# A change to a kernel

A Trainium2 kernel in raw Bass. Each change is traced through the code before it is run; then its result is given, and at the end why.

## The inputs

From the reference program:

~~~python
kernel_name = 'mk_decoder_postln_d1_seqx_r4_22a964'
~~~

The reference program's inputs, by name, type and shape:

~~~text
x: float32 [32, 256, 256]
ctx_1024: float32 [32, 120, 256]
L0_attn_latent_w: float32 [256, 72]
L0_attn_latent_b: float32 [72]
L0_attn_Wd_w: float32 [16, 256, 72]
L0_attn_Wd_b: float32 [16, 72]
L0_attn_out_w: float32 [1152, 256]
L0_attn_out_b: float32 [256]
L0_xattn_Wq: float32 [256, 16, 64]
L0_xattn_Wk: float32 [256, 16, 64]
L0_xattn_Wv: float32 [256, 16, 64]
L0_xattn_Wo: float32 [16, 64, 256]
L0_ffn_gate_w: float32 [16, 256]
L0_ffn_Wg: float32 [16, 512, 256]
L0_ffn_Wu: float32 [16, 512, 256]
L0_ffn_Wd: float32 [16, 256, 512]
L0_ffn_Ws_g: float32 [512, 256]
L0_ffn_Ws_u: float32 [512, 256]
L0_ffn_Ws_d: float32 [256, 512]
~~~

## The kernel

This version passes the check below. Parts that the changes do not touch are left out, as marked.

~~~python
from collections import namedtuple
from contextlib import ExitStack
import numpy as np
import concourse.bass as bass
from concourse import mybir
F32 = mybir.dt.float32
F32R = mybir.dt.float32r
U32 = mybir.dt.uint32
ALU = mybir.AluOpType
ACT = mybir.ActivationFunctionType
AXIS = mybir.AxisListType
P = 128
B, T, C = 32, 256, 256
H, L = 16, 72
S, DH = 120, 64
E, F = 16, 512
CAP = int(T * 2.0 / E)
KC = C // P
TT = T // P
NP = H // 2
SEQS = 4
BODY = SEQS * NP
BODIES = B // SEQS
RING = 4
# ... lines 25 to 27 left out
REST = 2 * L - P
AT = 96
# ... lines 30 to 37 left out
def need(eng, sem, count):
    if not isinstance(count, int) or count > 0:
        if isinstance(sem, Later):
            eng.wait_ge(sem.own, sem.base + count)
        else:
            eng.wait_ge(sem, count)
# ... lines 44 to 47 left out
def upto(J, g, per=1, more=0):
    return J * (BODY * per) + (per * (g + 1) + more)
def upto_seq(J, b, per=1, more=0):
    return J * (SEQS * per) + (per * (b + 1) + more)
def upto_pair(J, pr, per=1, more=0):
    return J * (SEQS // 2 * per) + (per * (pr + 1) + more)
def upto_two(J, b, per=1, more=0):
# ... lines 55 to 63 left out
def over_bodies(eng, body, first, end, after, begin=0):
    for J in range(begin, first):
# ... lines 66 to 69 left out
    for J in range(end, after):
# ... lines 71 to 75 left out
def two(pe, out, stat_hi, stat_lo, mov_hi, mov_lo, start, stop):
    pe.matmul(out, stat_hi, mov_hi, start=start, stop=False, skip_group_check=True)
    rows = slice(0, AT + REST)
# ... lines 79 to 95 left out
def f32(ap):
    return ap.bitcast(F32)
# ... lines 98 to 108 left out
def upto_slot(J, g, per=1, more=0):
    return J * (SA_BODY * per) + (per * (g + 1) + more)
def upto_group(J, c, per=1, more=0):
    return J * (SA_GROUPS * per) + (per * (c + 1) + more)
def upto_row(J, c, i, per=1, more=0):
    return J * (2 * SA_GROUPS * per) + (per * (2 * c + i + 1) + more)
def upto_tile(J, t, per=1, more=0):
    return J * (SA_GROUPS * QT * per) + (per * (t + 1) + more)
def upto_quad(J, g, per=1):
# ... lines 118 to 163 left out
def self_attention(nc, al, bank, ident, cross, d):
# ... lines 165 to 198 left out
    Q, SC, TR, PV, O = bank[0], bank[1:3], bank[3:5], bank[5], bank[6:8]
# ... lines 200 to 224 left out
    q_mm, qhi_done, qlo_done = al.sem("q_mm"), al.sem("qhi_done"), al.sem("qlo_done")
# ... lines 226 to 249 left out
    READ, STATS, RSTD, X1 = (LAST + OL + 1, LAST + OL + 2), (GROUP + 14, 2 * GROUP + 2), (GROUP + 15, 2 * GROUP + 3), (2 * GROUP + 2, 2 * GROUP + 5)
# ... lines 251 to 260 left out
        at = J * SA_BODY + m - STAGE_FROM - behind if isinstance(J, int) else -1
# ... lines 262 to 271 left out
    def sync(sp):
# ... lines 273 to 330 left out
        def slot(J, m):
# ... lines 332 to 368 left out
            if slot_exists(J, g) and packed(g) and g % QUAD == 1:
# ... lines 370 to 372 left out
                for to, rows, frm in ((y_lo[L:AT, y:y + 2, 1], slice(0, GAP), y_lo), (y_lo[L:AT, n:n + 2, 0], slice(GAP, 2 * GAP), y_lo),
                                      (y_lo[P - REST:P, n:n + 2, 0], slice(0, REST), y_hi), (y_lo[L:AT, n:n + 2, 1], slice(2 * GAP, L), y_lo)):
                    at = r if frm is y_hi else y
                    sp.dma_start(f32(to), f32(frm[rows, at:at + 2, 0])).then_inc(y_in, 16)
# ... lines 377 to 395 left out
    def gpsimd(pool):
# ... lines 397 to 414 left out
        def split_x(J, c, i):
            need(pool, xhi_done, upto_row(J, c, i))
            pool.tensor_tensor(x_lo[:, c % 2, :, i], xT_raw[:, :, i], f32(x_hi[:, c % 2, :, i]), ALU.subtract).then_inc(xlo_done, 1)
        def slot(J, m):
# ... lines 419 to 440 left out
            if u == KV_MM and group_exists(J, c):
# ... lines 442 to 445 left out
                pool.tensor_tensor(kvT_b[AT:AT + REST, c], kvT[0:REST], f32(kvT_b[0:REST, c]), ALU.subtract).then_inc(kvTb_done, 1)
# ... lines 447 to 449 left out
            for c, i in due(J, m, x1_at(J, m)):
                need(pool, x1_out[i], upto_group(J, c - 1, 16))
                need_alone(pool, rstd_done, upto_row(J, c, i), spare_pool)
                for t in range(TT):
                    pool.tensor_scalar(x1[:, i, t], res[:, i, t], meanvar[:, i, t, 0:1], rstd[:, i, t:t + 1],
                                       ALU.subtract, ALU.mult).then_inc(x1_done, 1)
# ... lines 456 to 468 left out
    def tensor(pe):
# ... lines 470 to 497 left out
        def slot(J, m):
            g = m - SL
            if slot_exists(J, g):
# ... lines 501 to 511 left out
                for hh in range(2):
                    need(pe, s_read, upto_slot(J, g - 1, 4, 2 * hh - 2))
                    for t in range(TT):
                        tk, keys = slice(t * P, t * P + P), slice(0, (t + 1) * P)
# ... lines 516 to 575 left out
            if slot_exists(J, g):
# ... lines 577 to 589 left out
                for part, n, a, hh in parts:
# ... lines 591 to 593 left out
                    rows = slice(0, AT + REST if a == 1 and (hh != 0 or not packed(g)) else P)
# ... lines 595 to 601 left out
    def scalar(act):
        def split_weight(k):
            name, n = SPLITS[k]
            if name == "lw":
                act.wait_ge(lw_in, 16)
                act.activation(lw_hi[:], lw_raw[:], ACT.Copy).then_inc(w_hi, 1)
            elif name == "wh":
                act.wait_ge(wh_in[n], 16)
                act.activation(wh_hi[:, :, wh_part(n)], wh_raw[:, :, wh_part(n)], ACT.Copy).then_inc(w_hi, 1)
            else:
                act.wait_ge(wd_in[n], 16)
                act.activation(wd_hi[:, :, wd_part(n)], wd_raw[:, :, wd_part(n)], ACT.Copy).then_inc(w_hi, 1)
        def split_ow(p):
            part, raw = ow_pair(p)
            act.wait_ge(ow_in[p % OW_RING], 32 * (p // OW_RING + 1))
            act.activation(part, raw, ACT.Copy).then_inc(owhi_done, 1)
        def split_x(J, c, i):
            need(act, xT_in, upto_group(J, c, 32))
            need(act, q_mm, upto_tile(J, (c - 1) * QT - 1))
            act.activation(x_hi[:, c % 2, :, i], xT_raw[:, :, i], ACT.Copy).then_inc(xhi_done, 1)
# ... lines 622 to 628 left out
        def slot(J, m):
# ... lines 630 to 650 left out
            if slot_exists(J, g):
# ... lines 652 to 658 left out
                act.activation(y_hi[:, r].rearrange("l h t -> l (h t)"), PV[:], ACT.Copy).then_inc(yhi_done, 1)
            g = m - TL
            if slot_exists(J, g):
                r = g % 2
                for hh in range(2):
# ... lines 664 to 666 left out
                    act.activation(pT_hi[:, r, hh], TR[hh][:, 0:3 * P], ACT.Copy).then_inc(pThi_done, 1)
            if u == KV_TR and group_exists(J, c):
                need(act, kv_tr, upto_group(J, c))
                need(act, pv_mm, upto_slot(J, (c - 1) * GROUP - 1))
                act.activation(kv_hi[:, c].rearrange("p i t l -> p (i t l)"), kv_bank(J, c)[:], ACT.Copy).then_inc(kvhi_done, 1)
# ... lines 672 to 689 left out
            for k, n, j in staged(J, m, 0):
# ... lines 691 to 693 left out
                act.activation(cross.st_hi[:], cross.st_raw[:, k % 2], ACT.Copy, scale=scale_of(n)).then_inc(sthi_done.own, 1)
        return slot
    def vector(dve):
        def split_weight(k):
# ... lines 698 to 701 left out
            dve.tensor_tensor(lo[:, :, cols], raw[:, :, cols], f32(hi[:, :, cols]), ALU.subtract).then_inc(w_lo, 1)
# ... lines 703 to 709 left out
        def split_first_x(i):
            dve.wait_ge(xhi_done, i + 1)
            dve.tensor_tensor(x_lo[:, 0, :, i], xT_raw[:, :, i], f32(x_hi[:, 0, :, i]), ALU.subtract).then_inc(xlo_done, 1)
        dve.sem_inc(qlo_done, DIRECT // 2)
# ... lines 714 to 718 left out
        def slot(J, m):
# ... lines 720 to 742 left out
            for h, r, hh in heads_at(J, m):
                dve.wait_ge(const, CONST)
                dve.wait_ge(head_hi, h + 1)
                dve.scalar_tensor_tensor(out=q[0:L, r, hh, 1].rearrange("p i t -> p (i t)"), in0=HEAD[h][0:L], scalar=hbias[0:L, h:h + 1],
                                         in1=f32(q[0:L, r, hh, 0].rearrange("p i t -> p (i t)")),
                                         op0=ALU.add, op1=ALU.subtract).then_inc(head_lo, 1)
            t = tile_at(J, m)
            if t is not None and group_exists(J, c):
                j = t % QT
                need(dve, qhi_done, upto_tile(J, t))
                dve.scalar_tensor_tensor(out=q_tile[:, t % 2, 1].rearrange("p i t -> p (i t)"), in0=Q[:], scalar=qbias[:, j:j + 1],
                                         in1=f32(q_tile[:, t % 2, 0].rearrange("p i t -> p (i t)")),
                                         op0=ALU.add, op1=ALU.subtract).then_inc(qlo_done, 1)
# ... lines 756 to 760 left out
            if slot_exists(J, g):
# ... lines 762 to 764 left out
                dve.tensor_tensor(y_lo[low, y_at(J, g)].rearrange("l h t -> l (h t)"), PV[low, :],
                                  f32(y_hi[low, r].rearrange("l h t -> l (h t)")), ALU.subtract).then_inc(ylo_done, 1)
            g = m - TL
            if slot_exists(J, g):
                r = g % 2
                for hh in range(2):
                    need(dve, pThi_done, upto_slot(J, g, 2, hh - 1))
                    dve.tensor_tensor(pT_lo[:, r, hh], TR[hh][:, 0:3 * P], f32(pT_hi[:, r, hh]),
                                      ALU.subtract).then_inc(pTlo_done, 1)
            if u == KV_TR and group_exists(J, c):
                need(dve, kvhi_done, upto_group(J, c))
                dve.tensor_tensor(kv_lo[:, c].rearrange("p i t l -> p (i t l)"), kv_bank(J, c)[:],
                                  f32(kv_hi[:, c].rearrange("p i t l -> p (i t l)")), ALU.subtract).then_inc(kv_done, 1)
# ... lines 778 to 798 left out
            for k, n, j in staged(J, m, 1):
                need(dve, sthi_done, k + 1)
                dve.scalar_tensor_tensor(out=cross.st_lo[:], in0=cross.st_raw[:, k % 2], scalar=scale_of(n),
                                         in1=f32(cross.st_hi[:]), op0=ALU.mult, op1=ALU.subtract).then_inc(stlo_done.own, 1)
# ... lines 803 to 811 left out
def cross_attention(nc, al, bank, ident, weight_of, token_of, first, cross, d):
# ... lines 813 to 818 left out
    q_hi, q_lo = al.split("q", [P, RING, T])
    v_hi, v_lo = al.split("v", [S, 2, NP, 3 * DH])
    k_hi, k_lo = al.split("k", [P, 2, NP, 2 * S])
    prob = al.sb("prob", [P, RING, TT, 2, S])
# ... lines 823 to 825 left out
    pT_hi, pT_lo = al.split("pT", [S, RING, 2, T])
# ... lines 827 to 830 left out
    first_token = al.sb("first_token", [CAP, SEQS, BODIES])
    logits_T = al.sb("logits_T", [2 * E, T])
    logits = al.sb("logits", [P, SEQS, TT, E])
    best, rows_total, rows_inverse = al.sb("best", [P, SEQS * TT]), al.sb("rows_total", [P, SEQS * TT]), al.sb("rows_inverse", [P, SEQS * TT])
    ex = al.sb("ex", [P, SEQS * TT, E])
    score = al.sb("score", [P, TT, SEQS * E])
    left = al.sb("left", [SEQS * E, T])
    value, index = al.sb("value", [SEQS * E, CAP]), al.sb("index", [SEQS * E, CAP], U32)
    index_f = al.sb("index_f", [SEQS * E, CAP])
    x_res, res = al.sb("x_res", [P, TT, C]), al.sb("res", [P, TT, C])
    stats, meanvar = al.sb("stats", [P, TT, 6]), al.sb("meanvar", [P, TT, 2])
    var_eps, rstd = al.sb("var_eps", [P, TT]), al.sb("rstd", [P, TT])
    x2 = al.sb("x2", [P, 2, TT, C])
    x2T = al.sb("x2T", [P, 2, KC, T], F32R)
    XT, M, QK, SC, TR, CX, O = *bank[0:3], bank[3:5], *bank[5:8]
    def qk_bank(J, g):
        return M if isinstance(J, int) and J == 0 and g in BESIDE else QK
    def qk_before(J, g):
        return 2 if isinstance(J, int) and J == 0 and g < NP - 1 else 1
    def values_at(J, m):
        if isinstance(J, int) and J == 0 and m < NP:
            return {1: ((0, 0),), V1_LATE: ((0, 1),)}.get(m, ())
        return ((m // NP, m % NP - 1),) if m % NP in (1, 2) and seq_exists(J, m // NP) else ()
    def v_bank(J, b, n):
        return SC[1] if isinstance(J, int) and J == 0 and b == 0 and n else M
    SCORES_T, VALUE_T, INDEX_T = XT[0:SEQS * E, 0:T], XT[0:CAP, SEQS * E:2 * SEQS * E], XT[0:CAP, 0:SEQS * E]
    GATE_T, LOGITS = M[0:2 * E, 0:T], M[:, T:T + TT * 2 * E]
# ... lines 858 to 861 left out
    x_tr, xThi_done, xTlo_done = al.sem("x_tr"), al.sem("xThi_done"), al.sem("xTlo_done")
    v_mm, vhi_done, vlo_done = al.sem("v_mm"), al.sem("vhi_done"), al.sem("vlo_done")
    k_mm, khi_done, klo_done = al.sem("k_mm"), al.sem("khi_done"), al.sem("klo_done")
    q_mm, qhi_done, qlo_done = al.sem("q_mm"), al.sem("qhi_done"), al.sem("qlo_done")
# ... lines 866 to 871 left out
    x2_tr, x2Thi_done, x2Tlo_done = al.sem("x2_tr"), al.sem("x2Thi_done"), al.sem("x2Tlo_done")
    g_mm, gT_done, g_tr, g_done = al.sem("g_mm"), al.sem("gT_done"), al.sem("g_tr"), al.sem("g_done")
# ... lines 874 to 878 left out
    NORM, X2T, GATE = 18, 20, 21
# ... lines 880 to 893 left out
    def sync(sp):
        def slot(J, m):
# ... lines 896 to 902 left out
            if m % NP == 0:
# ... lines 904 to 911 left out
                if i % 2 == 0 and seq_exists(J, i) and not (isinstance(J, int) and J == 0 and i == 0):
                    need(sp, clo_done, upto_pair(J, pr - 1))
                    for k in range(2):
                        sp.dma_start(cT_raw[:, :, k], d["ctxT"][J * SEQS + (i + k)].rearrange("(k p) s -> p k s", p=P)).then_inc(c_in, 16)
                if seq_exists(J, i) and not (isinstance(J, int) and J == 0 and i < 2):
                    need(sp, x_tr, upto_seq(J, i - 2))
                    sp.dma_start(x_raw[:, i % 2], d["x1"][J * SEQS + i].rearrange("(t p) c -> p t c", p=P)).then_inc(x_in[i % 2], 16)
                if seq_exists(J, i - 2):
                    need(sp, o_read, upto_seq(J, i - 3))
                    sp.dma_start(x_res[:], d["x1"][J * SEQS + (i - 2)].rearrange("(t p) c -> p t c", p=P)).then_inc(res_in, 16)
                if seq_exists(J, i - 3):
                    k = (i - 3) % 2
                    need(sp, x2_done, upto_seq(J, i - 3))
                    for to in ("x2", "acc"):
                        sp.dma_start(d[to][J * SEQS + (i - 3)].rearrange("(t p) c -> p t c", p=P), x2[:, k]).then_inc(x2_out[k], 16)
                    need_alone(sp, x2Tlo_done, upto_seq(J, i - 3), spare_sp)
                    sp.dma_start(d["x2T"][J * SEQS + (i - 3)], f32(x2T[:].rearrange("p h k t -> p (h k t)"))).then_inc(x2T_out, 16)
        return slot
    def gpsimd(pool):
# ... lines 931 to 947 left out
        def slot(J, m):
# ... lines 949 to 951 left out
            if step_exists(J, g):
                r = g % RING
                need_alone(pool, inv_done, upto(J, g), spare_pool)
                for t in range(TT):
                    for hh in range(2):
                        n = 2 * t + hh
                        ins = pool.tensor_scalar(prob[:, r, t, hh], prob[:, r, t, hh], inverse[:, r, n:n + 1], 1.0,
                                                 ALU.mult, ALU.mult)
                ins.then_inc(p_done, 1)
# ... lines 961 to 963 left out
            if isinstance(J, int) and J == BODIES and m in X0_IN:
                if m == X0_IN[0]:
# ... lines 966 to 968 left out
                    for i in range(2):
                        pool.wait_ge(x2_out[i], 32 * (SEQS * TILES // 2))
# ... lines 971 to 973 left out
            if isinstance(J, int) and J == BODIES and m == W1_LO:
                pool.wait_ge(x2_done, B)
                for n in range(4):
                    at = slice(n * 512, n * 512 + 512)
                    pool.wait_ge(first.hi_done, HI_COUNT[1, n // 2])
                    pool.tensor_tensor(first.next_lo[:, at], first.next_raw[:, at], f32(first.next_hi[:, at]),
                                       ALU.subtract).then_inc(first.pool_lo, 1)
        return slot
    def tensor(pe):
        first_use = {1: ((cross.wv_in, 32),), QL: ((cross.wkq_in, 64),), QL + 1: ((vlo_done, 1),), SL: ((const, 5),),
                     SL + 1: ((vlo_done, 2),), CL: ((const, 7), (cross.o_read, B)), OL: ((cross.wo_in, 32),), SL + NP: ((const, 11),),
                     CL + NP: ((const, 13),), GATE: ((gate_done, 1),)}
        def slot(J, m):
            if isinstance(J, int) and J == 0 and m in first_use:
                for sem, count in first_use[m]:
                    pe.wait_ge(sem, count)
            u = group_at(J, m, SCORES)
            if u is not None:
                need(pe, x2Tlo_done, at_most(upto_seq(J, (m - X2T) // NP), B))
                need_alone(pe, score_done, J + (u + 1), spare_pe)
                for t in range(TT):
                    mm = pe.transpose(SCORES_T[:, t * P:t * P + P], score[:, t], ident[:])
                mm.then_inc(s_tr, 1)
            u = group_at(J, m, COLS)
            if u is not None:
                need(pe, x2Tlo_done, at_most(upto_seq(J, (m - X2T) // NP), B))
                need(pe, xTlo_done, at_most(upto_seq(J, m // NP), B))
                need_alone(pe, as_float, J + (u + 1), spare_pe)
                pe.transpose(VALUE_T, value[:], ident[0:SEQS * E, 0:SEQS * E])
                pe.transpose(INDEX_T, index_f[:], ident[0:SEQS * E, 0:SEQS * E]).then_inc(iv_tr, 1)
            for b, n in values_at(J, m):
                need(pe, clo_done, upto_pair(J, b // 2))
                if v_bank(J, b, n) is M:
                    need(pe, vlo_done, upto_seq(J, b, 2, n - 2))
                if isinstance(J, int) and J == 0 and b == 1:
                    pe.wait_ge(qlo_done, BESIDE[-1] + 1)
                    pe.wait_ge(klo_done, BESIDE[-1] + 1)
                need(pe, g_done, upto_seq(J, b - 3))
                for k in range(KC):
                    half_n = slice(n * 512, n * 512 + 512)
                    mm = three(pe, v_bank(J, b, n)[0:S, :], cT_hi[:, k, b % 2], cT_lo[:, k, b % 2], w["wv"][0][:, k, half_n],
                               w["wv"][1][:, k, half_n], k == 0, k == KC - 1)
                mm.then_inc(v_mm, 1)
            g = m - SL
            if step_exists(J, g):
                r, b, p = g % RING, (g // NP) % 2, g % NP
                need(pe, qlo_done, upto(J, g))
                if b == 0:
                    need(pe, klo_done, upto_pair(J, g // (2 * NP), NP, p + 1 - NP))
                need(pe, exp_done, upto(J, g - 2, 4))
                for t in range(TT):
                    tk = slice(t * P, t * P + P)
                    mm = three(pe, SC[g % 2][:, t * 2 * S:(t + 1) * 2 * S], q_hi[:, r, tk], q_lo[:, r, tk], k_hi[:, b, p],
                               k_lo[:, b, p], True, True)
                mm.then_inc(s_mm, 1)
            if m % NP == 0 and seq_exists(J, m // NP):
                b = m // NP
                need(pe, x_in[b % 2], upto_pair(J, b // 2, 16))
                need(pe, x2Tlo_done, upto_seq(J, b - 3))
                need(pe, xTlo_done, upto_seq(J, b - 1))
                if group_at(J, m, SCORES + 2) is not None:
                    need(pe, left_done, (J + group_at(J, m, SCORES + 2)) * ROUNDS + 1)
                if group_at(J, m, COLS + 2) is not None:
                    need(pe, col_done, J + (group_at(J, m, COLS + 2) + 1))
                for k in range(KC):
                    for t in range(TT):
                        mm = pe.transpose(XT[:, k * T + t * P:k * T + t * P + P], x_raw[:, b % 2, t, k * P:k * P + P], ident[:])
                mm.then_inc(x_tr, 1)
            g = m - QL
            if step_exists(J, g):
                b, p = (g // NP) % 2, g % NP
                if p == 0:
                    need(pe, xTlo_done, upto_seq(J, g // NP))
                need(pe, qlo_done, upto(J, g - qk_before(J, g)))
                Q, K = qk_bank(J, g)[:, 0:T], qk_bank(J, g)[:, T:T + 2 * S]
                ws = slice(p * P, p * P + P)
                if b == 1 and p == 0:
                    need(pe, klo_done, upto_pair(J, g // (2 * NP), NP))
                if b == 0:
                    need(pe, clo_done, upto_pair(J, g // (2 * NP)))
                    need(pe, klo_done, upto_pair(J, g // (2 * NP), NP, p + 1 - qk_before(J, g) - NP))
                    for k in range(KC):
                        mm = three(pe, K, w["wk"][0][:, k, ws], w["wk"][1][:, k, ws],
                                   cT_hi[:, k].rearrange("p b s -> p (b s)"), cT_lo[:, k].rearrange("p b s -> p (b s)"),
                                   k == 0, k == KC - 1)
                    mm.then_inc(k_mm, 1)
                for k in range(KC):
                    mm = three(pe, Q, w["wq"][0][:, k, ws], w["wq"][1][:, k, ws], xT_hi[:, b, k], xT_lo[:, b, k],
                               k == 0, k == KC - 1)
                mm.then_inc(q_mm, 1)
            g = m - CL
            if step_exists(J, g):
                r, b, p = g % RING, (g // NP) % 2, g % NP
                if p == 0:
                    need(pe, vlo_done, upto_seq(J, g // NP, 2))
                need(pe, pTlo_done, upto(J, g))
                need(pe, cxlo_done, upto(J, g - 1))
                for hh in range(2):
                    win = slice(hh * DH, hh * DH + 2 * DH)
                    mm = three(pe, CX[:, 0:T], v_hi[:, b, p, win], v_lo[:, b, p, win], pT_hi[:, r, hh], pT_lo[:, r, hh],
# ... lines 1074 to 1076 left out
            if step_exists(J, g):
                r = g % RING
                need(pe, p_done, upto(J, g))
                need(pe, pTlo_done, upto(J, g - 1))
                for hh in range(2):
                    for t in range(TT):
                        mm = pe.transpose(TR[0:S, hh * T + t * P:hh * T + t * P + P], prob[:, r, t, hh], ident[:])
                mm.then_inc(p_tr, 1)
            if m % NP == X2T % NP and seq_exists(J, (m - X2T) // NP):
                b = (m - X2T) // NP
                need(pe, x2_done, upto_seq(J, b))
                need(pe, xTlo_done, at_most(upto_seq(J, b + 2), B))
                for k in range(KC):
                    for t in range(TT):
                        mm = pe.transpose(XT[:, k * T + t * P:k * T + t * P + P], x2[:, b % 2, t, k * P:k * P + P], ident[:])
                mm.then_inc(x2_tr, 1)
            if m % NP == GATE % NP and seq_exists(J, (m - GATE) // NP):
                b = (m - GATE) // NP
                need(pe, x2Tlo_done, upto_seq(J, b))
                need(pe, vlo_done, at_most(upto_seq(J, b + 2, 2), 2 * B))
                for k in range(KC):
                    both = gate[:, k].rearrange("p h e -> p (h e)")
                    for h in range(2):
                        mm = pe.matmul(GATE_T, both, x2T[:, h, k], start=k == 0 and h == 0, stop=k == KC - 1 and h == 1,
                                       skip_group_check=True)
                mm.then_inc(g_mm, 1)
            if m % NP == (GATE + 1) % NP and seq_exists(J, (m - GATE - 1) // NP):
                need_alone(pe, gT_done, upto_seq(J, (m - GATE - 1) // NP), spare_pe)
                for t in range(TT):
# ... lines 1106 to 1108 left out
            if step_exists(J, g):
                r, p = g % RING, g % NP
                need(pe, cxlo_done, upto(J, g))
                if p == 0:
                    need(pe, o_read, upto_seq(J, g // NP - 1))
# ... lines 1114 to 1119 left out
    def scalar(act):
        def slot(J, m):
            if m % (2 * NP) == 0 and seq_exists(J, m // NP):
# ... lines 1123 to 1126 left out
                act.activation(cT_hi[:], cT_raw[:], ACT.Copy).then_inc(chi_done, 1)
            if m % NP == 0 and seq_exists(J, m // NP):
# ... lines 1129 to 1131 left out
                act.activation(xT_hi[:, b % 2].rearrange("p k t -> p (k t)"), XT[:], ACT.Copy).then_inc(xThi_done, 1)
            if isinstance(J, int) and J == 0 and m == GATE_SPLIT:
                act.wait_ge(gate_in, 16)
                act.activation(gate[:, :, 0], gate_raw[:], ACT.Copy).then_inc(gatehi_done, 1)
            for b, n in values_at(J, m):
                if isinstance(J, int) and J == 0 and m == 1:
                    act.wait_ge(cross.o_mm, B * NP)
                need(act, v_mm, upto_seq(J, b, 2, n - 1))
                if n == 0:
                    need(act, cx_mm, upto(J, (b - 1) * NP - 1))
                for hh in range(2):
                    ins = act.activation(v_hi[:, b % 2, n * NP // 2:(n + 1) * NP // 2, hh * 2 * DH:hh * 2 * DH + DH],
                                         v_bank(J, b, n)[0:S, :].rearrange("s (p h k) -> s p h k", h=2, k=DH)[:, :, hh], ACT.Copy)
                ins.then_inc(vhi_done, 1)
            g = m - QL
            if step_exists(J, g):
                r, b, p = g % RING, (g // NP) % 2, g % NP
                need(act, q_mm, upto(J, g))
                need(act, s_mm, upto(J, g - RING))
                act.activation(q_hi[:, r], qk_bank(J, g)[:, 0:T], ACT.Copy).then_inc(qhi_done, 1)
                if b == 0:
                    need(act, k_mm, upto_pair(J, g // (2 * NP), NP, p + 1 - NP))
                    need(act, s_mm, upto(J, g - NP))
                    for hh in range(2):
                        rows = slice(hh * DH, hh * DH + DH)
                        ins = act.activation(k_hi[rows, :, p, hh * S:hh * S + S],
                                             qk_bank(J, g)[rows, T:T + 2 * S].rearrange("k (b s) -> k b s", b=2), ACT.Copy)
                    ins.then_inc(khi_done, 1)
            g = m - CL
            if step_exists(J, g):
                r = g % RING
                need(act, cx_mm, upto(J, g))
                need(act, o_mm, upto(J, g - RING))
                act.activation(c_hi[:, r], CX[:, 0:T], ACT.Copy).then_inc(cxhi_done, 1)
            g = m - TL
            if step_exists(J, g):
# ... lines 1168 to 1170 left out
                act.activation(pT_hi[:, r].rearrange("s h t -> s (h t)"), TR[0:S, :], ACT.Copy).then_inc(pThi_done, 1)
            if m % NP == X2T % NP and seq_exists(J, (m - X2T) // NP):
                b = (m - X2T) // NP
                need(act, x2_tr, upto_seq(J, b))
                need(act, g_mm, upto_seq(J, b - 1))
                need(act, x2T_out, upto_seq(J, b - 1, 16))
                act.activation(x2T[:, 0].rearrange("p k t -> p (k t)"), XT[:], ACT.Copy).then_inc(x2Thi_done, 1)
            if m % NP == GATE % NP and seq_exists(J, (m - GATE) // NP):
                b = (m - GATE) // NP
                need(act, g_tr, upto_seq(J, b - 1))
                need_alone(act, g_mm, upto_seq(J, b), spare_act)
                act.activation(logits_T[:], GATE_T, ACT.Copy).then_inc(gT_done, 1)
# ... lines 1183 to 1196 left out
            if isinstance(J, int) and J == BODIES and m in W0_HI:
# ... lines 1198 to 1200 left out
                act.activation(first.hi[:, at], first.raw[:, at], ACT.Copy).then_inc(first.hi_done, 1)
            if isinstance(J, int) and J == BODIES and m in W1_HI:
# ... lines 1203 to 1206 left out
                act.activation(first.next_hi[:, at], first.next_raw[:, at], ACT.Copy).then_inc(first.hi_done, 1)
        return slot
    def vector(dve):
        def slot(J, m):
            if m % (2 * NP) == 0 and seq_exists(J, m // NP):
                need(dve, chi_done, upto_pair(J, m // (2 * NP)))
                dve.tensor_tensor(cT_lo[:], cT_raw[:], f32(cT_hi[:]), ALU.subtract).then_inc(clo_done, 1)
            if m % NP == 0 and seq_exists(J, m // NP):
                b = m // NP
                need(dve, xThi_done, upto_seq(J, b))
                dve.tensor_tensor(xT_lo[:, b % 2].rearrange("p k t -> p (k t)"), XT[:],
                                  f32(xT_hi[:, b % 2].rearrange("p k t -> p (k t)")), ALU.subtract).then_inc(xTlo_done, 1)
            if isinstance(J, int) and J == 0 and m == GATE_SPLIT:
                dve.wait_ge(gatehi_done, 1)
                dve.tensor_tensor(gate[:, :, 1], gate_raw[:], f32(gate[:, :, 0]), ALU.subtract).then_inc(gate_done, 1)
            for b, n in values_at(J, m):
                if isinstance(J, int) and J == 0 and m == 1:
                    dve.wait_ge(cross.o_mm, B * NP)
                need(dve, vhi_done, upto_seq(J, b, 2, n - 1))
                for hh in range(2):
                    at = (slice(None), b % 2, slice(n * NP // 2, (n + 1) * NP // 2), slice(hh * 2 * DH, hh * 2 * DH + DH))
                    ins = dve.tensor_tensor(v_lo[at], v_bank(J, b, n)[0:S, :].rearrange("s (p h k) -> s p h k", h=2, k=DH)[:, :, hh],
                                            f32(v_hi[at]), ALU.subtract)
                ins.then_inc(vlo_done, 1)
            if m % NP == NORM % NP and seq_exists(J, (m - NORM) // NP):
                b = (m - NORM) // NP
                need(dve, o_mm, upto(J, (b + 1) * NP - 1))
                need(dve, res_in, upto_seq(J, b, 16))
# ... lines 1235 to 1237 left out
            if step_exists(J, g):
                r = g % RING
                need(dve, s_mm, upto(J, g))
                dve.tensor_reduce(shift[:, r], SC[g % 2][:, 0:TT * 2 * S].rearrange("p (n s) -> p n s", s=S), AXIS.X, ALU.max,
                                  negate=True).then_inc(max_done, 1)
            g = m - IL
            if step_exists(J, g):
                r = g % RING
                need(dve, exp_done, upto(J, g, 4))
                dve.reciprocal(inverse[:, r], total[:, r]).then_inc(inv_done, 1)
            g = m - QL
# ... lines 1249 to 1258 stand in the diff
                                                f32(k_hi[at]), ALU.subtract)
                    ins.then_inc(klo_done, 1)
            g = m - CL
            if step_exists(J, g):
                r = g % RING
                need(dve, cxhi_done, upto(J, g))
                dve.tensor_tensor(c_lo[:, r], CX[:, 0:T], f32(c_hi[:, r]), ALU.subtract).then_inc(cxlo_done, 1)
            g = m - TL
            if step_exists(J, g):
                r = g % RING
                need(dve, pThi_done, upto(J, g))
                dve.tensor_tensor(pT_lo[:, r].rearrange("s h t -> s (h t)"), TR[0:S, :],
                                  f32(pT_hi[:, r].rearrange("s h t -> s (h t)")), ALU.subtract).then_inc(pTlo_done, 1)
            if m % NP == (NORM + 1) % NP and seq_exists(J, (m - NORM - 1) // NP):
                b = (m - NORM - 1) // NP
                need(dve, rstd_done, upto_seq(J, b))
                need(dve, x2_out[b % 2], upto_pair(J, b // 2 - 1, 32))
                for t in range(TT):
                    ins = dve.tensor_scalar(x2[:, b % 2, t], res[:, t], meanvar[:, t, 0:1], rstd[:, t:t + 1],
                                            ALU.subtract, ALU.mult)
                ins.then_inc(x2_done, 1)
            if m % NP == NORM % NP and seq_exists(J, (m - NORM) // NP):
                b = (m - NORM) // NP
                need(dve, o_read, upto_seq(J, b))
                for t in range(TT):
                    dve.bn_stats(stats[:, t], res[:, t]).then_inc(st_done, 1)
                need_alone(dve, st_done, upto_seq(J, b, TT), spare_dve)
# ... lines 1286 to 1289 left out
            if m % NP == X2T % NP and seq_exists(J, (m - X2T) // NP):
                b = (m - X2T) // NP
                need(dve, x2Thi_done, upto_seq(J, b))
                dve.tensor_tensor(x2T[:, 1].rearrange("p k t -> p (k t)"), XT[:],
                                  f32(x2T[:, 0].rearrange("p k t -> p (k t)")), ALU.subtract).then_inc(x2Tlo_done, 1)
            if m % NP == (GATE + 1) % NP and seq_exists(J, (m - GATE - 1) // NP):
# ... lines 1296 to 1299 left out
                dve.tensor_reduce(logits[:, b % SEQS], LOGITS.rearrange("p (t h e) -> p t e h", h=2, e=E), AXIS.X,
                                  ALU.add).then_inc(g_done, 1)
            u = group_at(J, m, SOFT)
            if u is not None:
# ... lines 1304 to 1307 left out
                dve.tensor_tensor(ex[:], rows_of, bc(best[:]), ALU.subtract).then_inc(soft, 1)
            u = group_at(J, m, SOFT + 1)
            if u is not None:
# ... lines 1311 to 1315 left out
                for t in range(TT):
                    ins = dve.tensor_tensor(score[:, t].rearrange("p (b e) -> p b e", e=E),
                                            ex[:].rearrange("p (b t) e -> p b t e", t=TT)[:, :, t],
                                            bc(rows_inverse[:]).rearrange("p (b t) e -> p b t e", t=TT)[:, :, t], ALU.mult)
                ins.then_inc(score_done, 1)
# ... lines 1321 to 1342 left out
            if u is not None:
                if isinstance(J, int) and J + u == 0:
                    dve.wait_ge(first_done, SEQS)
                need(dve, iv_tr, J + (u + 1))
                for q in range(SEQS):
                    dve.tensor_copy(weight_of[q * CAP:(q + 1) * CAP, :, bass.ds(J + u, 1)].rearrange("c e o -> c (e o)"),
                                    VALUE_T[:, q * E:q * E + E])
                    ins = dve.tensor_scalar(token_of[q * CAP:(q + 1) * CAP, :, bass.ds(J + u, 1)].rearrange("c e o -> c (e o)"),
                                            INDEX_T[:, q * E:q * E + E], first_token[:, q, bass.ds(J + u, 1)], None, ALU.add)
                ins.then_inc(col_done, 1)
            if isinstance(J, int) and J == BODIES and m in W0_LO:
# ... lines 1354 to 1356 left out
                dve.tensor_tensor(first.lo[:, at], first.raw[:, at], f32(first.hi[:, at]), ALU.subtract).then_inc(first.lo_done, 1)
            if isinstance(J, int) and J == BODIES and m == W1_DOWN:
                dve.wait_ge(first.hi_done, HI_COUNT[1, 2])
                dve.tensor_tensor(first.next_lo[:, WD], first.next_raw[:, WD], f32(first.next_hi[:, WD]),
                                  ALU.subtract).then_inc(first.lo_done, 1)
# ... lines 1362 to 1443 left out
def experts(al, bank, ident, weight_of, token_of, ahead, first, done, d):
# ... lines 1445 to 1461 left out
    DB, GB, UB = bank[2:4], bank[4:6], bank[6:8]
# ... lines 1463 to 1482 left out
    def starts(J, b, n=0):
# ... lines 1484 to 1490 left out
    def n_of(J, n, per=1, more=0):
# ... lines 1492 to 1628 left out
    def tensor(pe):
# ... lines 1630 to 1676 left out
        def rows(J, n):
# ... lines 1678 to 1761 left out
    def scalar(act):
        def split(J, e, part):
# ... lines 1764 to 1768 left out
            act.activation(w_hi[e][:, at], w_raw[e][:, at], ACT.Copy).then_inc(whi_done, 1)
        def part(J, m, f):
# ... lines 1771 to 1775 left out
            if exists(J, n):
# ... lines 1777 to 1783 left out
                if 0 < f <= FT:
                    need(act, hid_done, n_of(J, n, FT, f - FT))
                    act.activation(h_hi[:, i, f - 1], hid[:, (f - 1) % 2], ACT.Copy).then_inc(hhi_done, 1)
            if f == ROWS:
                if isinstance(J, int) and J == 1 and m == 3:
                    act.wait_ge(ahead.shared_in, 48)
                    for raw, hi, _ in ahead.shared:
                        act.activation(hi[:], raw[:], ACT.Copy).then_inc(ahead.shared_hi, 1)
# ... lines 1792 to 1798 left out
        def rows(J, n):
            if exists(J, n):
# ... lines 1801 to 1803 left out
                for k in range(KC):
                    ins = act.activation(x_hi[:, i, k], xt_bank(J, n)[k][:], ACT.Copy)
                ins.then_inc(xhi_done.own, 1)
        def evict(J, n):
            if exists(J, n):
# ... lines 1809 to 1813 left out
                for t in range(2):
                    j = c * TILES + t
                    ins = act.activation(out[:, i, t], DB[0][:, t * C:t * C + C], ACT.Copy,
                                         scale=weight_of[:, expert_at(J, n), j:j + 1])
                ins.then_inc(act_out, 1)
        def shared_up(J, b):
# ... lines 1820 to 1831 left out
            for fp in range(FP):
                need(act, shid_done, upto_two(J, b, FP, fp - FP + 1))
                act.activation(h_hi[:, i, 2 * fp:2 * fp + 2, 0:T], hid[:, fp].rearrange("p (f t) -> p f t", t=T),
                               ACT.Copy).then_inc(shhi_done.own, 1)
# ... lines 1836 to 1843 left out
    def vector(dve):
        def split(J, e, part):
            at = PARTS[part]
            need(dve, whi_done, split_by(J, e, part))
            dve.tensor_tensor(w_lo[e][:, at], w_raw[e][:, at], f32(w_hi[e][:, at]), ALU.subtract).then_inc(wlo_done, 1)
        def part(J, m, f):
# ... lines 1850 to 1854 left out
            if exists(J, n):
# ... lines 1856 to 1862 left out
                if 0 < f <= FT:
                    need(dve, hhi_done, n_of(J, n, FT, f - FT))
                    dve.tensor_tensor(h_lo[:, i, f - 1], hid[:, (f - 1) % 2], f32(h_hi[:, i, f - 1]),
                                      ALU.subtract).then_inc(hlo_done, 1)
            if f == ROWS:
                if isinstance(J, int) and J == 1 and m == 3:
                    for k, (raw, hi, lo) in enumerate(ahead.shared):
                        dve.wait_ge(ahead.shared_hi, k + 1)
                        dve.tensor_tensor(lo[:], raw[:], f32(hi[:]), ALU.subtract).then_inc(shared_lo, 1)
# ... lines 1872 to 1878 left out
        def rows(J, n):
            if exists(J, n):
                i = n % 2
                need(dve, xhi_done, n_of(J, n))
                for k in range(KC):
                    ins = dve.tensor_tensor(x_lo[:, i, k], xt_bank(J, n)[k][:], f32(x_hi[:, i, k]), ALU.subtract)
                ins.then_inc(xlo_done.own, 1)
        def evict(J, n):
            if exists(J, n):
# ... lines 1888 to 1892 left out
                for t in range(2, TILES):
                    j = c * TILES + t
                    ins = dve.tensor_scalar(out[:, i, t], DB[1][:, (t - 2) * C:(t - 1) * C], weight_of[:, expert_at(J, n), j:j + 1],
                                            None, ALU.mult)
                ins.then_inc(dve_out, 1)
        def shared_up(J, b):
# ... lines 1899 to 1909 left out
            for fp in range(FP):
                need(dve, shhi_done, upto_two(J, b, FP, fp - FP + 1))
                dve.tensor_tensor(h_lo[:, i, 2 * fp:2 * fp + 2, 0:T], hid[:, fp].rearrange("p (f t) -> p f t", t=T),
                                  f32(h_hi[:, i, 2 * fp:2 * fp + 2, 0:T]), ALU.subtract).then_inc(shlo_done.own, 1)
# ... lines 1914 to 1931 left out
        def row_out(J, b, tiles, n):
# ... lines 1933 to 1936 left out
            for t in tiles:
                ins = dve.tensor_scalar(y[:, b % 2, t], res[:, t], meanvar[:, t, 0:1], rstd[:, t:t + 1],
                                        ALU.subtract, ALU.mult)
            ins.then_inc(y_done.own, 1)
# ... lines 1941 to 1962 left out
def program(nc, d):
    with ExitStack() as ctx:
        al = Alloc(nc, ctx, "all")
        bank = [ctx.enter_context(nc.psum_tensor(f"bank{i}", [P, 512], F32)) for i in range(8)]
# ... lines 1967 to 2005 left out
def kernel(**inputs):
# ... lines 2007 to 2015 left out
    def filled(h):
        own, lent, n = ow[:, h * C:(h + 1) * C], ow[:, (h - h % QUAD) * C:(h - h % QUAD + 1) * C], h % QUAD
        apart = not packed(h)
        rows = np.zeros((P, C), ow.dtype)
# ... lines 2020 to 2054 left out
~~~

## The check

Each version is built for the chip and then run in the instruction-level simulator with its race detector on. The run must end, and the outputs must be finite and agree with the reference within bounds. A version can fail by a data race, a semaphore race, a deadlock, NaN or inf, wrong values, a read of memory that it has not written, or a refusal by the build. The simulator fills memory that was never written with NaN and refuses most reads of bytes that still belong to an earlier tile.

## Change 1, to the kernel above

~~~diff
--- before.py
+++ after.py
@@ -1249,10 +1249,9 @@
             if step_exists(J, g):
                 r, b, p = g % RING, (g // NP) % 2, g % NP
                 need(dve, qhi_done, upto(J, g))
+                dve.tensor_tensor(q_lo[:, r], qk_bank(J, g)[:, 0:T], f32(q_hi[:, r]), ALU.subtract).then_inc(qlo_done, 1)
                 if b == 0:
                     need(dve, khi_done, upto_pair(J, g // (2 * NP), NP, p + 1 - NP))
-                dve.tensor_tensor(q_lo[:, r], qk_bank(J, g)[:, 0:T], f32(q_hi[:, r]), ALU.subtract).then_inc(qlo_done, 1)
-                if b == 0:
                     for hh in range(2):
                         at = (slice(hh * DH, hh * DH + DH), slice(None), p, slice(hh * S, hh * S + S))
                         ins = dve.tensor_tensor(k_lo[at], qk_bank(J, g)[hh * DH:hh * DH + DH, T:T + 2 * S].rearrange("k (b s) -> k b s", b=2),
~~~

### Trace

1. The diff has one hunk, in `cross_attention`'s vector `slot`, under `step_exists(J, g)` with `g = m - QL`. The `q_lo` subtraction, with its `qlo_done` increment, moves above `need(dve, khi_done, ...)`. The two `if b == 0:` blocks become one, so the `khi_done` wait now precedes only the `k_lo` loop. Touched: `q_lo`, `q_hi`, `k_lo`, `k_hi`, the PSUM bank from `qk_bank(J, g)`, and `qhi_done`, `khi_done`, `qlo_done`, `klo_done`.

2. Bank layout. `XT, M, QK, SC, TR, CX, O = *bank[0:3], bank[3:5], *bank[5:8]` makes M bank 1 and QK bank 2. Each is [128, 512] F32, 2 KiB per partition. Q is columns 0:256 (bytes 0 to 1023). K is `T:T + 2 * S`, columns 256:496 (bytes 1024 to 1983). Q and K of one step therefore share one bank, in all four quadrants.

3. Is `q_lo` still computed from finished data? `need(dve, qhi_done, upto(J, g))` stays ahead of it. `qhi_done` comes from `act.activation(q_hi[:, r], ...).then_inc(qhi_done, 1)`, which itself waited on `q_mm`. At J = 0, g = 0 the count is 1; at g = 8 it is 9. Q is complete in PSUM and `q_hi[:, r]` is written, so the values are right.

4. Is the ring slot `q_lo[:, r]` free, r = g % 4? The preceding activation waits `need(act, s_mm, upto(J, g - RING))`, so the scores of g - 4 have read both halves before `qhi_done` rises. The write is ordered through that wait.

5. Does an earlier `qlo_done` let the tensor engine overwrite K? The next projection with b = 0 also waits `klo_done` at `p + 1 - qk_before(J, g) - NP`. At b = 1, p = 0 it waits `klo_done` for the full NP. The scores wait `klo_done` at `p + 1 - NP` when b = 0. The value matmuls at J = 0, b = 1 wait both `qlo_done` and `klo_done` up to `BESIDE[-1] + 1`. No K read loses its guard against a matmul.

6. Is `k_lo` still guarded? `need(dve, khi_done, ...)` stands before the `hh` loop. Increments remain one per step, so the counts keep their totals, and the tensor engine still feeds `q_mm` and `k_mm` without needing anything newly delayed. No cycle appears.

7. What else did the removed ordering hold back? Before, for b = 0, the `q_lo` read waited for `khi_done`, meaning the scalar engine had finished both K activations on this bank. Now it waits only for `qhi_done`. The scalar stream after that increment is `need(act, k_mm, ...)`, `need(act, s_mm, upto(J, g - NP))`, then two activations reading `qk_bank(J, g)[rows, T:T + 2 * S]` for rows 0:64 and 64:128.

8. Run g = 0, J = 0: p = 0, b = 0. The tensor engine issues K with `k_mm` to 1, then Q with `q_mm` to 1. The `s_mm` count for g - 8 is not positive, so it gives no wait. When the q activation completes, `qhi_done` = 1: the vector engine may start `q_lo`, reading columns 0:256 on partitions 0:128. The scalar engine meanwhile reads columns 256:496 on partitions 0:64, then 64:128. Same bank, same quadrants, two engines.

9. Does anything order the two? The K activations wait on no `qlo_done`, and the `q_lo` read waits on no `khi_done`. In a middle step, g = 19 (b = 0, p = 3, r = 3), `k_mm` is already met before `q_mm`, and `s_mm` through g = 11 is long past, so both engines go at the same moment. For b = 1 no K activation exists, so those steps are clean; the first b = 0 step already exposes the overlap.

10. Do disjoint columns and read against read excuse it? The Trainium skill's PSUM page says any two of tensor, scalar and vector engines on one bank and 32-partition quadrant at once collide, scalar read with vector read included, disjoint columns included; it raises an error and readers get wrong data. Elsewhere the kernel splits such work by bank: in `evict` the scalar engine takes `DB[0]` and the vector engine `DB[1]`.

11. Operand legality is unchanged: one PSUM input, one SBUF input, the same shapes, no new space.

12. Weighing: values, ring slots, counts and K overwrites all close. The unordered reads of bank 1 or 2 by scalar and vector engines do not close, and they recur at every b = 0 step. The forecast is a PSUM bank conflict reported as a race; the residual doubt is whether two reads are flagged.

Verdict before the run: it fails with a data race (chance of passing: 13 in 100).

### Result

The version failed with a data race.

~~~text
PsumBankConflict: PSUM bank conflict (core 0): DVE READ(bank2) and the earlier Activation READ(bank2) both use PSUM bank 2, partitions 0-31, and nothing orders them: the earlier instruction is Activation instruction #2057 and engine DVE is only synchronized with Activation instructions through #2056.
Prior Instruction I-38258 : ACT Activation wait:S[ca_k_mm]>=1 out=[dt.float32r@ca_k_hi_set:[[3840, 64], [1920, 2], [1, 120]]] in=[dt.float32@bank2_set+256:[[512, 64], [1, 240]], 0, 1, 0] func=ActivationFunctionType.Copy 
Current Instruction I-49037 : DVE TensorTensor wait:S[ca_qhi_done]>=1 out=[dt.float32r@ca_q_lo_set:[[1024, 128], [1, 256]]] in=[dt.float32@bank2_set:[[512, 128], [1, 256]], dt.float32@ca_q_hi_set:[[1024, 128], [1, 256]]] op=AluOpType.subtract  update:S[ca_qlo_done]++1
~~~

## Trying a fix

Steps 7 to 9 found it. Activation #2057 (I-38258) is the first K split, bank2+256, 64 rows. DVE's `q_lo` read, I-49037, waits `ca_qhi_done>=1`, covering only #2056. Making the K split wait for `qlo_done` orders the pair while `q_lo` stays early.

~~~diff
--- before.py
+++ after.py
@@ -1152,4 +1152,5 @@
                 if b == 0:
                     need(act, k_mm, upto_pair(J, g // (2 * NP), NP, p + 1 - NP))
+                    need(act, qlo_done, upto(J, g))
                     need(act, s_mm, upto(J, g - NP))
                     for hh in range(2):
~~~

At g = 0 the K splits now wait for `qlo_done` 1, so the shared bank is read by one engine at a time. The following `qlo_done` increment needs a later `qhi_done`, hence comes after this wait. The new risk is a cycle: the vector engine passes `exp_done` and `o_mm` waits before `q_lo`. Should `IL` equal the left-out lag of the exponentials, it would deadlock; a later `IL` is likely. Chance of passing: 86 in 100.

The patched version passed the check.

The pass confirms that waiting for `qlo_done` before the K splits orders the reported pair, and that the feared cycle through `IL`, a guess at left-out lines, did not arise; the patched version was not run on a chip. It cures the fault and keeps the change's early `q_lo`. It gives up starting the K splits, and the scalar work behind them, while `q_lo` is being computed.

## Why change 1 failed

The deciding rule is the message's, with the Trainium skill's PSUM page behind it: two engines in one bank and quadrant with nothing ordering them conflict, two reads at disjoint columns included.

Before the change, `need(dve, khi_done, ...)` stood ahead of `q_lo`, and `khi_done` rises after the last K copy. By that page a chip is harmed whenever the two overlap: `PSUM_COLLISION` and mostly wrong data for the colliding readers. Not run.

The trace in hindsight. Steps 7 to 10 decided it, and they hold: the wait that went with the move, then the two readers in one bank with nothing between them. Recounted: g = 19 gives b = 0, p = 3, r = 3, and the `k_mm` wait at g = 0 is 8 + 1 - 8 = 1. Step 9's remark that the `s_mm` count is long past holds, since the q copy already waited for g - RING = 15. "bank 1 or 2" leans on `BESIDE`, whose value is not printed; the message shows bank 2. The result settles step 12's doubt: two reads are flagged.

To carry over. When a wait is moved below a PSUM read, list what other engines do in that bank and quadrant until the wait is met; a read by the scalar engine at other columns still needs ordering against a vector read.
